# Layer-1 attention pipeline: reordering of the tensor, vector and scalar engines' work within each score step

A Trainium2 kernel in raw Bass, reviewed for correctness before it was run.

## The reference

~~~python
import numpy as np
import jax
import jax.numpy as jnp
def _softmax(x, axis=-1):
    return jax.nn.softmax(x, axis=axis)
def _gelu(x):
    return jax.nn.gelu(x, approximate=True)
def _silu(x):
    return jax.nn.silu(x)
def _sigmoid(x):
    return jax.nn.sigmoid(x)
def _layernorm(x, axis=-1, eps=1e-05):
    m = jnp.mean(x, axis=axis, keepdims=True)
    v = jnp.var(x, axis=axis, keepdims=True)
    return (x - m) / jnp.sqrt(v + eps)
def _scatter_add(tgt, idx, src, axis=0):
    return tgt.at[idx].add(src)
def _segment_sum(src, seg, n):
    return jax.ops.segment_sum(src, seg, n)
kernel_name = 'mk_recurrent_d2_jaxref_r8_880052'
def setup_inputs(seed: int=0):
    np.random.seed(seed)
    _w = jnp.asarray
    def _L0_attn_setup():
        import math
        import jax, jax.numpy as jnp
        import numpy as np
        H = 32
        NOPE = 64
        ROPE = 64
        VD = 128
        QHD = NOPE + ROPE
        KVR = 32
        EPS = 1e-06
        def _yarn_cos_sin(seq_len, dim=ROPE, base=10000.0, factor=128.0, beta_fast=32.0, beta_slow=1.0, orig_max=1024, mscale=1.0, mscale_all_dim=1.0):
            def corr_dim(r):
                return dim * math.log(orig_max / (r * 2 * math.pi)) / (2 * math.log(base))
            low = max(math.floor(corr_dim(beta_fast)), 0)
            high = min(math.ceil(corr_dim(beta_slow)), dim - 1)
            hi = high + 0.001 if low == high else float(high)
            ramp = np.clip((np.arange(dim // 2, dtype=np.float32) - low) / (hi - low), 0.0, 1.0)
            inv_freq_mask = 1.0 - ramp
            freq_extra = 1.0 / base ** (np.arange(0, dim, 2, dtype=np.float32) / dim)
            freq_inter = freq_extra / factor
            inv_freq = freq_inter * (1.0 - inv_freq_mask) + freq_extra * inv_freq_mask
            t = np.arange(seq_len, dtype=np.float32)
            freqs = np.outer(t, inv_freq)
            emb = np.concatenate([freqs, freqs], axis=-1)
            def gm(s, m):
                return 1.0 if s <= 1 else 0.1 * m * math.log(s) + 1.0
            ms = gm(factor, mscale) / gm(factor, mscale_all_dim)
            return (jnp.asarray(np.cos(emb) * ms), jnp.asarray(np.sin(emb) * ms))
        def _rmsnorm(x, w, eps=EPS):
            var = jnp.mean(jnp.square(x), axis=-1, keepdims=True)
            return x * jax.lax.rsqrt(var + eps) * w
        def _deinterleave(x):
            d = x.shape[-1]
            x = x.reshape(*x.shape[:-1], d // 2, 2)
            return jnp.concatenate([x[..., 0], x[..., 1]], axis=-1)
        def _rotate_half(x):
            d = x.shape[-1] // 2
            return jnp.concatenate([-x[..., d:], x[..., :d]], axis=-1)
        def _apply_rope(x, cos, sin):
            return x * cos + _rotate_half(x) * sin
        key = jax.random.key(seed)
        ks = jax.random.split(key, 6)
        B, S, D = (1, 256, 512)
        std = 0.02
        return {'x': jax.random.normal(ks[0], (B, S, D), dtype=jnp.float32), 'wq_a': jax.random.normal(ks[1], (128, D), dtype=jnp.float32) * std, 'q_a_ln_w': jnp.ones((128,), dtype=jnp.float32), 'wq_b': jax.random.normal(ks[2], (H * QHD, 128), dtype=jnp.float32) * std, 'wkv_a': jax.random.normal(ks[3], (KVR + ROPE, D), dtype=jnp.float32) * std, 'kv_a_ln_w': jnp.ones((KVR,), dtype=jnp.float32), 'wkv_b': jax.random.normal(ks[4], (H * (NOPE + VD), KVR), dtype=jnp.float32) * std, 'wo': jax.random.normal(ks[5], (D, H * VD), dtype=jnp.float32) * std}
    _L0_attn_in = _L0_attn_setup()
    def _L0_ffn_setup():
        import jax, jax.numpy as jnp
        import numpy as np
        IMAGE_START_POS = 34
        Q_START = IMAGE_START_POS + 72 + 1
        Q_END = -1
        LORA_ALPHA = 32
        LORA_RANK = 16
        SCALING = LORA_ALPHA / LORA_RANK
        key = jax.random.key(seed)
        ks = jax.random.split(key, 7)
        B_, S, D, O, E, R = (4, 256, 512, 512, 8, LORA_RANK)
        s = 0.02
        return {'x': jax.random.normal(ks[0], (B_, S, D), jnp.float32), 'W': jax.random.normal(ks[1], (O, D), jnp.float32) * s, 'b': jax.random.normal(ks[2], (O,), jnp.float32) * s, 'A': jax.random.normal(ks[3], (E, R, D), jnp.float32) * s, 'B': jax.random.normal(ks[4], (E, O, R), jnp.float32) * s, 'router_W': jax.random.normal(ks[5], (E, D), jnp.float32) * s, 'router_b': jax.random.normal(ks[6], (E,), jnp.float32) * s}
    _L0_ffn_in = _L0_ffn_setup()
    def _L1_attn_setup():
        import jax, jax.numpy as jnp
        import numpy as np
        B, C, L = (64, 64, 512)
        key = jax.random.key(seed)
        x = jax.random.normal(key, (B, C, L), dtype=jnp.float32)
        return {'x': x}
    _L1_attn_in = _L1_attn_setup()
    def _L1_ffn_setup():
        import jax, jax.numpy as jnp
        import numpy as np
        H, F, E, K = (512, 800, 8, 2)
        B, S = (1, 64)
        key = jax.random.key(seed)
        k0, k1, k2, k3, k4 = jax.random.split(key, 5)
        x = jax.random.normal(k0, (B, S, H), dtype=jnp.float32)
        gate_w = jax.random.normal(k1, (E, H), dtype=jnp.float32) * 0.02
        w1 = jax.random.normal(k2, (E, F, H), dtype=jnp.float32) * 0.02
        w3 = jax.random.normal(k3, (E, F, H), dtype=jnp.float32) * 0.02
        w2 = jax.random.normal(k4, (E, H, F), dtype=jnp.float32) * 0.02
        return {'x': x, 'gate_w': gate_w, 'w1': w1, 'w2': w2, 'w3': w3}
    _L1_ffn_in = _L1_ffn_setup()
    _d = {'L0_attn_x': _L0_attn_in['x'], 'L0_attn_wq_a': _L0_attn_in['wq_a'], 'L0_attn_q_a_ln_w': _L0_attn_in['q_a_ln_w'], 'L0_attn_wq_b': _L0_attn_in['wq_b'], 'L0_attn_wkv_a': _L0_attn_in['wkv_a'], 'L0_attn_kv_a_ln_w': _L0_attn_in['kv_a_ln_w'], 'L0_attn_wkv_b': _L0_attn_in['wkv_b'], 'L0_attn_wo': _L0_attn_in['wo'], 'L0_ffn_W': _L0_ffn_in['W'], 'L0_ffn_b': _L0_ffn_in['b'], 'L0_ffn_A': _L0_ffn_in['A'], 'L0_ffn_B': _L0_ffn_in['B'], 'L0_ffn_router_W': _L0_ffn_in['router_W'], 'L0_ffn_router_b': _L0_ffn_in['router_b'], 'L1_ffn_gate_w': _L1_ffn_in['gate_w'], 'L1_ffn_w1': _L1_ffn_in['w1'], 'L1_ffn_w2': _L1_ffn_in['w2'], 'L1_ffn_w3': _L1_ffn_in['w3']}
    _x0 = _d['L0_attn_x']
    _d['L0_attn_x'] = jax.random.normal(jax.random.fold_in(jax.random.key(seed), 1), (8, 256, 512), dtype=_x0.dtype)
    del _x0
    return _d
def reference(L0_attn_x, L0_attn_wq_a, L0_attn_q_a_ln_w, L0_attn_wq_b, L0_attn_wkv_a, L0_attn_kv_a_ln_w, L0_attn_wkv_b, L0_attn_wo, L0_ffn_W, L0_ffn_b, L0_ffn_A, L0_ffn_B, L0_ffn_router_W, L0_ffn_router_b, L1_ffn_gate_w, L1_ffn_w1, L1_ffn_w2, L1_ffn_w3):
    def _L0_attn_ref(x, wq_a, q_a_ln_w, wq_b, wkv_a, kv_a_ln_w, wkv_b, wo):
        import math
        import jax, jax.numpy as jnp
        import numpy as np
        H = 32
        NOPE = 64
        ROPE = 64
        VD = 128
        QHD = NOPE + ROPE
        KVR = 32
        EPS = 1e-06
        def _yarn_cos_sin(seq_len, dim=ROPE, base=10000.0, factor=128.0, beta_fast=32.0, beta_slow=1.0, orig_max=1024, mscale=1.0, mscale_all_dim=1.0):
            def corr_dim(r):
                return dim * math.log(orig_max / (r * 2 * math.pi)) / (2 * math.log(base))
            low = max(math.floor(corr_dim(beta_fast)), 0)
            high = min(math.ceil(corr_dim(beta_slow)), dim - 1)
            hi = high + 0.001 if low == high else float(high)
            ramp = np.clip((np.arange(dim // 2, dtype=np.float32) - low) / (hi - low), 0.0, 1.0)
            inv_freq_mask = 1.0 - ramp
            freq_extra = 1.0 / base ** (np.arange(0, dim, 2, dtype=np.float32) / dim)
            freq_inter = freq_extra / factor
            inv_freq = freq_inter * (1.0 - inv_freq_mask) + freq_extra * inv_freq_mask
            t = np.arange(seq_len, dtype=np.float32)
            freqs = np.outer(t, inv_freq)
            emb = np.concatenate([freqs, freqs], axis=-1)
            def gm(s, m):
                return 1.0 if s <= 1 else 0.1 * m * math.log(s) + 1.0
            ms = gm(factor, mscale) / gm(factor, mscale_all_dim)
            return (jnp.asarray(np.cos(emb) * ms), jnp.asarray(np.sin(emb) * ms))
        def _rmsnorm(x, w, eps=EPS):
            var = jnp.mean(jnp.square(x), axis=-1, keepdims=True)
            return x * jax.lax.rsqrt(var + eps) * w
        def _deinterleave(x):
            d = x.shape[-1]
            x = x.reshape(*x.shape[:-1], d // 2, 2)
            return jnp.concatenate([x[..., 0], x[..., 1]], axis=-1)
        def _rotate_half(x):
            d = x.shape[-1] // 2
            return jnp.concatenate([-x[..., d:], x[..., :d]], axis=-1)
        def _apply_rope(x, cos, sin):
            return x * cos + _rotate_half(x) * sin
        B, S, D = x.shape
        m = 0.1 * 1.0 * math.log(128.0) + 1.0
        softmax_scale = QHD ** (-0.5) * m * m
        q = _rmsnorm(x @ wq_a.T, q_a_ln_w) @ wq_b.T
        q = q.reshape(B, S, H, QHD)
        q_nope, q_pe = (q[..., :NOPE], q[..., NOPE:])
        ckv_kpe = x @ wkv_a.T
        ckv, k_pe = (ckv_kpe[..., :KVR], ckv_kpe[..., KVR:])
        kv = _rmsnorm(ckv, kv_a_ln_w) @ wkv_b.T
        kv = kv.reshape(B, S, H, NOPE + VD)
        k_nope, v = (kv[..., :NOPE], kv[..., NOPE:])
        cos, sin = _yarn_cos_sin(S)
        q_pe = _apply_rope(_deinterleave(q_pe), cos[None, :, None, :], sin[None, :, None, :])
        k_pe = _apply_rope(_deinterleave(k_pe), cos[None, :, :], sin[None, :, :])
        q_full = jnp.concatenate([q_nope, q_pe], axis=-1)
        k_full = jnp.concatenate([k_nope, jnp.broadcast_to(k_pe[:, :, None, :], (B, S, H, ROPE))], axis=-1)
        scores = jnp.einsum('bqhd,bkhd->bhqk', q_full, k_full) * softmax_scale
        causal = jnp.tril(jnp.ones((S, S), dtype=bool))
        scores = jnp.where(causal[None, None], scores, jnp.finfo(scores.dtype).min)
        attn = jax.nn.softmax(scores, axis=-1)
        out = jnp.einsum('bhqk,bkhd->bqhd', attn, v).reshape(B, S, H * VD)
        return out @ wo.T
    def _L0_ffn_ref(x, W, b, A, B, router_W, router_b):
        import jax, jax.numpy as jnp
        import numpy as np
        IMAGE_START_POS = 34
        Q_START = IMAGE_START_POS + 72 + 1
        Q_END = -1
        LORA_ALPHA = 32
        LORA_RANK = 16
        SCALING = LORA_ALPHA / LORA_RANK
        x_q = x[:, Q_START:Q_END, :]
        q = x_q.mean(axis=1)
        logits = q @ router_W.T + router_b
        routing = jax.nn.softmax(logits, axis=-1)
        base = x @ W.T + b
        t = jnp.einsum('bsd,erd->bser', x, A)
        lora = jnp.einsum('bser,eor,be->bso', t, B, routing) * SCALING
        return base + lora
    def _L1_attn_ref(x):
        import jax, jax.numpy as jnp
        import numpy as np
        B, C, L = (64, 64, 512)
        b, c, l = x.shape
        q = jnp.transpose(x, (2, 0, 1))
        scale = jnp.asarray(c, x.dtype) ** 0.5
        scores = jnp.einsum('lnc,lmc->lnm', q, q) / scale
        prob = jax.nn.softmax(scores, axis=-1)
        msg = jnp.einsum('lnm,lmc->lnc', prob, q)
        return x + jnp.transpose(msg, (1, 2, 0))
    def _L1_ffn_ref(x, gate_w, w1, w2, w3):
        import jax, jax.numpy as jnp
        import numpy as np
        H, F, E, K = (512, 800, 8, 2)
        B, S = (1, 64)
        b, s, h = x.shape
        xt = x.reshape(-1, h)
        T = xt.shape[0]
        logits = xt @ gate_w.T
        probs = jax.nn.softmax(logits, axis=-1)
        top_vals, top_idx = jax.lax.top_k(probs, K)
        top_vals = top_vals / jnp.sum(top_vals, axis=-1, keepdims=True)
        w_full = jnp.zeros((T, E), dtype=xt.dtype).at[jnp.arange(T)[:, None], top_idx].add(top_vals)
        h1 = jnp.einsum('th,efh->tef', xt, w1)
        h3 = jnp.einsum('th,efh->tef', xt, w3)
        act = jax.nn.silu(h1) * h3
        expert_out = jnp.einsum('tef,ehf->teh', act, w2)
        y = jnp.einsum('te,teh->th', w_full, expert_out)
        return y.reshape(b, s, h)
    x = L0_attn_x
    xn = _layernorm(x, axis=-1)
    s = _L0_attn_ref(xn, L0_attn_wq_a, L0_attn_q_a_ln_w, L0_attn_wq_b, L0_attn_wkv_a, L0_attn_kv_a_ln_w, L0_attn_wkv_b, L0_attn_wo)
    g = _silu(_L0_ffn_ref(xn, L0_ffn_W, L0_ffn_b, L0_ffn_A, L0_ffn_B, L0_ffn_router_W, L0_ffn_router_b))
    x = x + s * g
    xn = _layernorm(x, axis=-1)
    s = _L1_attn_ref(xn)
    g = _silu(_L1_ffn_ref(xn, L1_ffn_gate_w, L1_ffn_w1, L1_ffn_w2, L1_ffn_w3))
    x = x + s * g
    return x
_drawn_inputs = setup_inputs
def setup_inputs(seed=0):
    import zlib
    import numpy as np
    out = dict(_drawn_inputs(seed))
    spreads = {'L0_attn_q_a_ln_w': (1.0, 0.6), 'L0_attn_kv_a_ln_w': (1.0, 0.6)}
    factors = {'L0_attn_wq_a': 8.0,
     'L0_attn_wq_b': 8.0,
     'L0_attn_wkv_a': 6.703,
     'L0_attn_wkv_b': 6.364,
     'L0_attn_wo': 7.035,
     'L0_ffn_W': 7.728,
     'L0_ffn_b': 8.0,
     'L0_ffn_A': 8.0,
     'L0_ffn_B': 8.0,
     'L0_ffn_router_W': 8.0,
     'L0_ffn_router_b': 8.0,
     'L1_ffn_gate_w': 8.0,
     'L1_ffn_w1': 8.0,
     'L1_ffn_w2': 8.0,
     'L1_ffn_w3': 8.0}
    for name, (base, spread) in spreads.items():
        noise = np.random.default_rng([zlib.crc32(name.encode()), seed]).standard_normal(out[name].shape)
        drawn = base * np.exp(spread * noise) if base else spread * noise
        out[name] = jnp.asarray(drawn.astype(out[name].dtype))
    for name, factor in factors.items():
        out[name] = (out[name] * factor).astype(out[name].dtype)
    return out
~~~

## The kernel before

This version passed the check below.

Parts that the change does not touch are left out, as marked.

~~~python
import math
from contextlib import ExitStack
import numpy as np
import concourse.bass as bass
from concourse import mybir
F32 = mybir.dt.float32
F32R = mybir.dt.float32r
BF16 = mybir.dt.bfloat16
I32 = mybir.dt.int32
ALU = mybir.AluOpType
ACT = mybir.ActivationFunctionType
AX = mybir.AxisListType
ds = bass.ds
P = 128
NB, SEQ, D = 8, 256, 512
NT = NB * SEQ // P
KT_PER_D = D // P
H, NOPE, ROPE, VD, KVR, QR = 32, 64, 64, 128, 32, 128
KC = ROPE + KVR
QKW = QR + KC
NE, RANK = 8, 16
E, FF = 8, 800
FT = FF // P
FR = FF - FT * P
MSCALE = 0.1 * math.log(128.0) + 1.0
SCALE = (NOPE + ROPE) ** -0.5 * MSCALE * MSCALE
LORA_SCALE = 2.0
MEAN_FROM, MEAN_TO = 107, 255
LN_EPS, RMS_EPS = 1e-5, 1e-6
BIG = -1.0e30
HIGH, LOW = 0, 1
PASSES = ((HIGH, HIGH), (HIGH, LOW), (LOW, HIGH))
NBLK = 2 * NB * SEQ // P + E - 1
PT_RING = 8
CONSTS = {}
# ... lines 36 to 40 left out
NCONST = _at
LAYER1_AT, LAYER2_AT = CONSTS["causal"][0], CONSTS["same_l"][0]
W13 = KT_PER_D * 2 * FF
SLOT = W13 + (FT + 1) * D
CHUNK = 2 * FF
CHUNKS = ([(k * 2 * FF, P, 2 * FF) for k in range(KT_PER_D)] +
          [(W13 + t * D, P, FT // 2 * D) for t in (0, FT // 2)] + [(W13 + FT * D, 3 * FR, D)])
REST_LOW = slice(0, FR)
REST_ALOW = slice(2 * FR, 3 * FR)
def shape_constants():
# ... lines 51 to 75 left out
    put("earlier_e", np.tile((e[None, :] < e[:, None]).reshape(1, -1), (P, 1)))
    put("tile_starts", np.tile([-1] + [P * k for k in range(1, 16)], (P, 1)))
    put("block_ids", np.tile(np.arange(NBLK), (P, 1)))
# ... lines 79 to 90 left out
def build(nc, a, out):
    with ExitStack() as ctx:
        s = Stages(nc, ctx, a, out)
        def sb(scope, name, shape, dt=F32):
            return scope.enter_context(nc.sbuf_tensor(name, shape, dt))
# ... lines 96 to 107 left out
        s.bank = [ctx.enter_context(nc.psum_tensor(f"bank{i}", [P, 1024], F32)) for i in range(4)]
        s.x1 = nc.dram_tensor("x_after_layer1", [NB * SEQ, D], F32, kind="Internal").ap()
        s.gates = nc.dram_tensor("gates", [NB * SEQ, D], F32, kind="Internal").ap()
        s.gates_stored = s.sem("gates_stored")
        s.messages = nc.dram_tensor("layer2_attention", [NB * SEQ, D], F32, kind="Internal").ap()
        s.xs = nc.dram_tensor("rows_by_expert", [NBLK * P, D], F32, kind="Internal").ap()
        s.ys = nc.dram_tensor("results_by_row", [NBLK * P, D], F32, kind="Internal").ap()
# ... lines 115 to 148 left out
class Stages:
# ... lines 150 to 153 left out
    def psum(self, i):
        return self.bank[i // 2][:, 512 * (i % 2):512 * (i % 2) + 512]
    def const(self, name, pattern=None, **k):
        at, n = CONSTS[name]
        v = self.C[:, at - self.C_from:at - self.C_from + n]
        return v.rearrange(pattern, **k) if pattern else v
    def sem(self, name):
        return self.ctx.enter_context(self.nc.semaphore(name))
# ... lines 162 to 172 left out
def first_projections(s):
# ... lines 174 to 184 left out
    W = s.carve(KT_PER_D, D)
    A = s.carve(KT_PER_D, P)
    B = s.carve(D)
# ... lines 188 to 199 left out
    GROUPS = ((0, 1), (1, 3), (3, 6), (6, 11), (11, 16))
# ... lines 201 to 215 left out
    with nc.Block() as block:
# ... lines 217 to 249 left out
        def _(act):
# ... lines 251 to 266 left out
            def fold_leaves(i):
                act.wait_ge(foldo, i + 1)
                nc.scalar.activation(s.Wo[:, HIGH, i], psum(6 + i % 2), ACT.Copy).then_inc(foldo_out, 1)
            junks = Chain(act, junk_done)
            turn_out(0)
            for t in range(NT):
                if t + 1 < NT:
                    turn_out(t + 1)
                if t == 2:
                    act.wait_ge(rope_in, 16)
                    nc.scalar.activation(wq[:, HIGH, :, 0:ROPE], rope_raw, ACT.Copy).then_inc(rope_high, 1)
                act.wait_ge(qka_out, t + 1)
                if t:
# ... lines 280 to 292 left out
        def _(dve):
# ... lines 294 to 299 left out
            for g, (t0, t1) in enumerate(GROUPS):
# ... lines 301 to 306 left out
                step.wait()
                v.tensor_scalar(mv[:, q, 1], mv[:, q, 1], LN_EPS, None, ALU.add).then_inc(var_ready, 1)
                if g + 1 < len(GROUPS):
                    statistics(g + 1)
                dve.wait_ge(std_ready, g + 1)
                rsqrt_refined(v, step, rs[:, q], tmp[:, q], mv[:, q, 1])
                for t in range(t0, t1):
                    v.tensor_scalar(XN[:, t], X[:, t], mv[:, t, 0:1], rs[:, t:t + 1], ALU.subtract,
                                    ALU.mult).then_inc(xn_ready, 1)
            dve.wait_ge(consts_in, 48)
            v.tensor_copy(s.identb[:, :], ident)
            v.tensor_copy(s.maskb[:, :], const("causal"))
            for g in range(2):
                dve.wait_ge(foldq_out, g + 1)
                v.tensor_tensor(wq[:, LOW, 16 * g:16 * g + 16, ROPE:KC], psum(4 + g).rearrange("p (h c) -> p h c", h=16),
                                wq[:, HIGH, 16 * g:16 * g + 16, ROPE:KC], ALU.subtract).then_inc(foldq_low, 1)
            def fold_rest(i):
                dve.wait_ge(foldo_out, i + 1)
                v.tensor_tensor(s.Wo[:, LOW, i], psum(6 + i % 2), s.Wo[:, HIGH, i], ALU.subtract).then_inc(foldo_low, 1)
            dve.wait_ge(means, 1)
            v.tensor_copy(qm[0:NB], psum(6)[0:NB]).then_inc(means_out, 1)
# ... lines 328 to 331 left out
            step.then(v.tensor_reduce(m8[0:NB], lg[0:NB], AX.X, ALU.max))
            v.tensor_scalar(m8[0:NB], m8[0:NB], -1.0, None, ALU.mult).then_inc(logits_out, 2)
            dve.wait_ge(exps, 1)
            step.then(v.reciprocal(sm8[0:NB], sm8[0:NB]))
            step.then(v.tensor_scalar(lg[0:NB], ex[0:NB], sm8[0:NB], LORA_SCALE, ALU.mult, ALU.mult))
            v.tensor_copy(rexp[0:NB], lg[0:NB].unsqueeze(2).broadcast_to([NB, NE, RANK])).then_inc(rexp_ready, 1)
# ... lines 338 to 340 left out
            for t in range(NT):
                ps = psum(2 + t % 2)
                dve.wait_ge(lo_done, t + 1)
                if t >= 2:
                    dve.wait_ge(gate_done, t - 1)
                v.tensor_scalar(tT[:, t % 2], ps[:, 256:256 + P], rt[:, t // 2:t // 2 + 1], None,
                                ALU.mult).then_inc(tT_ready, 1)
                v.tensor_copy(s.QKA[:, t], ps[:, 0:QKW]).then_inc(qka_out, 1)
                if t == 3:
                    dve.wait_ge(rope_high, 1)
                    v.tensor_tensor(wq[:, LOW, :, 0:ROPE], rope_raw, wq[:, HIGH, :, 0:ROPE],
                                    ALU.subtract).then_inc(foldq_low, 1)
                dve.wait_ge(gate_done, t + 1)
                v.tensor_tensor(XN[:, t], psum(4 + t % 2), bias, ALU.add).then_inc(gate_out, 1)
# ... lines 355 to 428 left out
def rsqrt_refined(v, step, r, root, x):
    step.then(v.reciprocal(r, root))
    step.then(v.tensor_tensor(root, r, r, ALU.mult))
    step.then(v.tensor_tensor(root, root, x, ALU.mult))
    step.then(v.tensor_scalar(root, root, -0.5, 1.5, ALU.mult, ALU.add))
    step.then(v.tensor_tensor(r, r, root, ALU.mult))
def normalise_latents(s):
    nc, sem, psum, const, ident = s.nc, s.sem, s.psum, s.const, s.ident
    QKA = s.QKA
# ... lines 438 to 449 left out
    with nc.Block() as block:
# ... lines 451 to 459 left out
        def _(dve):
# ... lines 461 to 471 left out
            for g in range(4):
                dve.wait_ge(tq, 4 + g + 1)
                v.tensor_scalar(s.KT[0:KC, 512 * g:512 * g + 512], psum(4 + g)[0:KC], SCALE, None, ALU.mult)
        @block.gpsimd
        def _(pool):
# ... lines 477 to 508 left out
def attention(s):
    nc, sem, psum, const, ident = s.nc, s.sem, s.psum, s.const, s.ident
    X = s.X
    s.at = s.keep
    QT = s.carve(2, H, P)
    Pr = s.carve(4, 4, SEQ)
    PT = s.PT
    OT = s.OT
# ... lines 517 to 521 left out
    qs, Wq = s.qs, s.Wq
    nb, sm, rs = s.carve(2, 4), s.carve(2, 4), s.carve(2, 4)
    st, mv = s.carve(6), s.carve(2)
    half = ROPE // 2
    cos = const("cos", "p (k c) -> p k c", k=2)
    sin = const("sin", "p (k c) -> p k c", k=2)
    (scored, bias_ready, expd, summed, normed, chunk_done, roped, q_added, q_turned, q_out, p_turned, p_out,
     k1_turned, k1_out, pv_done, o_out, proj_done, proj_used, x_done, q_staged, q_low, v_staged, x_summed,
     stats_done, o_low) = (sem(n) for n in (
         "scored", "bias_ready", "expd", "summed", "normed", "chunk_done", "roped", "q_added", "q_turned",
         "q_out", "p_turned", "p_out", "k1_turned", "k1_out", "pv_done", "o_out", "proj_done", "proj_used",
         "x_done", "q_staged", "q_low", "v_staged", "x_summed",
         "stats_done", "o_low"))
    gate_in = [sem(f"gate_in{i}") for i in range(2)]
    LAST = NB - 1
    PRO = 8
    def scores_bank(m):
        return s.bank[m % 2]
    def k1_before(m):
        return m - 1 if m < 2 else max(0, m - 9)
    def kw(m):
        return P if m % 16 < 8 else SEQ
    def pt_slot(m, kt):
        return m % 8 if m < 8 else (m % 4) * 2 + kt
    def heads(m):
        u = m % 8
        return [4 * (4 * (u // 4) + ii) + u % 4 for ii in range(4)]
    class PE:
        def __init__(self, pe):
            self.pe = pe
        def chunk(self, b, m, n):
            pe = self.pe
            qt = (m // 8 + 1) % 2
            pe.wait_ge(chunk_free := roped, n + PRO) if not (isinstance(n, int) and n + PRO <= 0) else None
            if m % 8 == 0:
                pe.wait_ge(q_low, 1 if m < 0 else b * 2 + (2 if m == 0 else 3))
            u = m % 8
            for i, (of_q, of_w) in enumerate(PASSES):
# ... lines 560 to 562 left out
        def turn_q(self, b, m, n):
            pe = self.pe
            pe.wait_ge(q_added, n + PRO)
            if not (isinstance(n, int) and n + PRO <= 1):
                pe.wait_ge(q_out, n + PRO - 1)
            if m >= 0 and not (isinstance(b, int) and b == 0 and k1_before(m) <= 0):
                pe.wait_ge(k1_out, b * 8 + k1_before(m))
            for hh in range(4):
                last = nc.tensor.transpose(psum(4)[0:KC, P * hh:P * hh + P], qtok[:, (m - 1) % 2, hh], ident)
            last.then_inc(q_turned, 1)
        def score(self, b, m, n):
            pe = self.pe
            qt, u = m // 8, m % 8
            pe.wait_ge(q_out, b * 16 + 8 * qt + 4 * (u // 4 + 1))
            if not (isinstance(n, int) and n < 2):
                pe.wait_ge(expd, n - 1)
            w = kw(m)
            ps = scores_bank(m)
            for hh, h in enumerate(heads(m)):
                nc.tensor.matmul(ps[:, w * hh:w * hh + w], QT[0:KC, qt, h], s.KT[0:KC, ds(b * SEQ, w)],
                                 start=True, stop=False, skip_group_check=True)
                last = nc.tensor.matmul(ps[:, w * (hh + 1) - P:w * (hh + 1)], s.identb[:, :], s.maskb[:, :],
                                        start=False, stop=True, skip_group_check=True)
            last.then_inc(scored, 1)
        def turn_p(self, m, n, kt):
            pe = self.pe
            pe.wait_ge(normed, n + 1)
            if kt == 0 and not (isinstance(n, int) and n < 1):
                pe.wait_ge(p_out, n)
            for hh in range(4):
                last = nc.tensor.transpose(psum(5 - kt)[:, P * hh:P * hh + P],
                                           Pr[:, m % 4, hh, P * kt:P * kt + P], ident)
            last.then_inc(k1_turned if kt else p_turned, 1)
        def values(self, b, g, n):
            pe = self.pe
            last_m = 4 * g + 3
            pe.wait_ge(p_out, n + 1)
            if kw(last_m) == SEQ:
                pe.wait_ge(k1_out, b * 8 + (last_m - 8) + 1)
            if not (isinstance(n, int) and n < 4):
                pe.wait_ge(o_low, b * 4 + g)
            if g == 0:
                pe.wait_ge(v_staged, b + 1)
            tiles = kw(last_m) // P
            for kt in range(tiles):
                for j in range(4):
                    last = nc.tensor.matmul(psum(7)[32 * j:32 * j + 32], cks[:, kt], PT[:, pt_slot(4 * g + j, kt)],
                                            start=(kt == 0), stop=(kt == tiles - 1))
            last.then_inc(pv_done, 1)
        def project(self, b, qt):
            pe = self.pe
            pe.wait_ge(o_low, b * 4 + 2 * qt + 2)
            for p, (of_o, of_w) in enumerate(PASSES):
                for i in range(8):
                    last = nc.tensor.matmul(psum(6), OT[:, of_o, P * i:P * i + P], s.Wo[:, of_w, i],
                                            start=(p == 0 and i == 0), stop=(p == 2 and i == 7))
            last.then_inc(proj_done, 1)
    def last_entry(b):
        return isinstance(b, int) and b >= LAST
    def chunk_here(b, m, live):
        return live and not (last_entry(b) and m >= 8)
    def chunk_turned(b, m, live):
        return live and not (last_entry(b) and m >= 9)
    def chunks_before(b, m, n, live):
        return n + PRO if not last_entry(b) or (b == LAST and m <= 8) else 16 * NB
    def parts(b, m, first):
        def behind(lag):
            if m - lag >= 0:
                return b, m - lag
            return None if first else (b - 1, m - lag + 16)
        return behind
    def pe_step(pe, b, m, first=False, live=True):
        n = b * 16 + m
        w = PE(pe)
        behind = parts(b, m, first)
        if m in (5, 13) and not (first and m == 5) or (not live and m == 3):
            bb, qt = (b - 1, 1) if m in (5, 3) else (b, 0)
            pe.wait_ge(roped, chunks_before(b, m, n, live))
            w.project(bb, qt)
        if live:
            w.score(b, m, n)
            if chunk_here(b, m, live):
                if m in (5, 13) and not (first and m == 5):
                    pe.wait_ge(proj_used, b * 2 if m == 5 else b * 2 + 1)
                w.chunk(b, m, n)
        three = behind(3)
        if three and (live or m < 3) and three[1] % 4 == 3:
            w.values(three[0], three[1] // 4, n - 3)
        two = behind(2)
        if two and (live or m < 2):
            if kw(two[1]) == SEQ:
                if last_entry(b) and (b > LAST or m > 10):
                    pe.wait_ge(k1_out, two[0] * 8 + two[1] - 8)
                else:
                    pe.wait_ge(q_out, min(n + PRO - 1, 16 * NB) if last_entry(b) else n + PRO - 1)
                w.turn_p(two[1], n - 2, 1)
            w.turn_p(two[1], n - 2, 0)
        if chunk_turned(b, m, live):
            w.turn_q(b, m, n)
    def dve_step(dve, b, m, first=False, live=True):
        v = nc.vector
        n = b * 16 + m
        behind = parts(b, m, first)
        if m == 3 and live:
            if not first:
                dve.wait_ge(pv_done, b * 4)
            v.tensor_copy(cks, s.KR[:, ds(b * 2, 2), ROPE:KC]).then_inc(v_staged, 1)
        tile = None
        if m in (5, 13) and not (first and m == 5) or (not live and m == 3):
            tile = b * 2 - 1 if m in (5, 3) else b * 2
            dve.wait_ge(proj_done, tile + 1)
            if not (isinstance(tile, int) and tile == 0):
                dve.wait_ge(x_done, tile)
                dve.wait_ge(stats_done, tile * 3)
            dve.wait_ge(gate_in[0 if m == 13 else 1], b * 16 + 16 if m == 13 else b * 16)
            v.tensor_tensor(x_new, psum(6), gate[:, 0 if m == 13 else 1], ALU.mult).then_inc(proj_used, 1)
            dve.wait_ge(proj_used, tile + 1)
            v.tensor_tensor(x_new, X[:, ds(tile, 1)].rearrange("p t n -> p (t n)"), x_new, ALU.add).then_inc(x_summed, 1)
        if live:
            par, w = m % 2, kw(m)
            dve.wait_ge(scored, n + 1)
            v.tensor_reduce(nb[:, par], scores_bank(m)[:, 0:4 * w].rearrange("p (h k) -> p h k", h=4), AX.X,
                            ALU.max, negate=True).then_inc(bias_ready, 1)
            if chunk_here(b, m, live):
                rope(dve, b, m, n)
            if m in (1, 9) and not last_entry(b):
                tile = b * 2 + (2 if m == 1 else 3)
                dve.wait_ge(q_staged, tile + 1)
                v.tensor_tensor(qs[:, LOW, m // 9], s.QAT[:, ds(tile, 1)].rearrange("p t n -> p (t n)"),
                                qs[:, HIGH, m // 9], ALU.subtract).then_inc(q_low, 1)
                tile = None
        one = behind(1)
        if one and (live or m < 1):
            dve.wait_ge(expd, n)
            if not (isinstance(n, int) and n < 3):
                dve.wait_ge(normed, n - 2)
            v.reciprocal(rs[:, one[1] % 2], sm[:, one[1] % 2]).then_inc(summed, 1)
        two = behind(2)
        if two and (live or m < 2):
            dve.wait_ge(p_turned, n - 1)
            v.tensor_copy(PT[:, pt_slot(two[1], 0)], psum(5)).then_inc(p_out, 1)
        three = behind(3)
        if three and (live or m < 3) and three[1] % 4 == 3:
            dve.wait_ge(o_out, three[0] * 4 + three[1] // 4 + 1)
            half_of = slice(4 * P * (three[1] // 4 % 2), 4 * P * (three[1] // 4 % 2 + 1))
            v.tensor_tensor(OT[:, LOW, half_of], psum(7), OT[:, HIGH, half_of], ALU.subtract).then_inc(o_low, 1)
        if tile is not None:
            dve.wait_ge(x_summed, tile + 1)
            v.bn_stats(st, x_new).then_inc(stats_done, 1)
            dve.wait_ge(stats_done, tile * 3 + 1)
            dve.nop(nofuse=True)
            v.bn_aggr(mv, st).then_inc(stats_done, 1)
            dve.wait_ge(stats_done, tile * 3 + 2)
            v.tensor_copy(s.mv[:, ds(tile, 1)].rearrange("p t n -> p (t n)"), mv).then_inc(stats_done, 1)
    def rope(dve, b, m, n):
        v = nc.vector
        par, k = m % 2, (m // 8 + 1) % 2
        q = psum(6)[:, 0:4 * KC].rearrange("p (h c) -> p h c", h=4)
        dve.wait_ge(chunk_done, n + PRO + 1)
        if not (isinstance(n, int) and n + PRO < 2):
            dve.wait_ge(q_turned, n + PRO - 1)
        def over_h(table):
            return table.unsqueeze(1).broadcast_to([P, 4, table.shape[-1]])
        v.tensor_tensor(qtok[:, par], q, over_h(cos[:, k]), ALU.mult)
        v.tensor_tensor(qrot[:, par, :, 0:half], q[:, :, half:ROPE], over_h(sin[:, k, 0:half]), ALU.mult)
        v.tensor_tensor(qrot[:, par, :, half:ROPE], q[:, :, 0:half], over_h(sin[:, k, half:ROPE]),
                        ALU.mult).then_inc(roped, 1)
    def act_step(act, b, m, first=False, live=True):
        sc = nc.scalar
        n = b * 16 + m
        behind = parts(b, m, first)
        two = behind(2)
        if two and (live or m < 2) and kw(two[1]) == SEQ:
            act.wait_ge(k1_turned, two[0] * 8 + two[1] - 8 + 1)
            sc.activation(PT[:, pt_slot(two[1], 1)], psum(4), ACT.Copy).then_inc(k1_out, 1)
        if live:
            if m == 1 and not last_entry(b):
                act.wait_ge(chunk_done, b * 16 + PRO)
                sc.activation(qs[:, HIGH, 0], s.QAT[:, ds(b * 2 + 2, 1)].rearrange("p t n -> p (t n)"),
                              ACT.Copy).then_inc(q_staged, 1)
            if m == 9 and not last_entry(b):
                act.wait_ge(chunk_done, b * 16 + PRO + 8)
                sc.activation(qs[:, HIGH, 1], s.QAT[:, ds(b * 2 + 3, 1)].rearrange("p t n -> p (t n)"),
                              ACT.Copy).then_inc(q_staged, 1)
            par, w = m % 2, kw(m)
            act.wait_ge(bias_ready, n + 1)
            for hh in range(4):
                last = sc.activation(Pr[:, m % 4, hh, 0:w], scores_bank(m)[:, w * hh:w * hh + w], ACT.Exp,
                                     bias=nb[:, par, hh:hh + 1], accum_out=sm[:, par, hh:hh + 1])
            last.then_inc(expd, 1)
            if chunk_turned(b, m, live):
                q_leaves(act, m, n)
        three = behind(3)
        if three and (live or m < 3) and three[1] % 4 == 3:
            act.wait_ge(pv_done, three[0] * 4 + three[1] // 4 + 1)
            hf = three[1] // 4 % 2
            sc.activation(OT[:, HIGH, 4 * P * hf:4 * P * hf + 4 * P], psum(7), ACT.Copy).then_inc(o_out, 1)
        if m in (5, 13) and not (first and m == 5) or (not live and m == 3):
            tile = b * 2 - 1 if m in (5, 3) else b * 2
            act.wait_ge(x_summed, tile + 1)
            nc.scalar.activation(X[:, ds(tile, 1)].rearrange("p t n -> p (t n)"), x_new, ACT.Copy).then_inc(x_done, 1)
    def q_leaves(act, m, n):
        act.wait_ge(q_turned, n + PRO)
        qt, u = ((m - 1) // 8 + 1) % 2, (m - 1) % 8
        nc.scalar.activation(QT[0:KC, qt, 4 * u:4 * u + 4], psum(4)[0:KC].rearrange("p (h q) -> p h q", h=4),
                             ACT.Copy).then_inc(q_out, 1)
    def pool_step(pool, b, m, first=False, live=True):
        g = nc.gpsimd
        n = b * 16 + m
        one = parts(b, m, first)(1)
        if one and (live or m < 1):
            pool.wait_ge(summed, n)
            w = kw(one[1])
            pr = Pr[:, one[1] % 4, :, 0:w]
            g.tensor_tensor(pr, pr, rs[:, one[1] % 2].unsqueeze(2).broadcast_to([P, 4, w]), ALU.mult).then_inc(normed, 1)
        if chunk_here(b, m, live):
            q_sum(pool, m, n)
    def q_sum(pool, m, n):
        pool.wait_ge(roped, n + PRO + 1)
        q = qtok[:, m % 2, :, 0:ROPE]
        nc.gpsimd.tensor_tensor(q, q, qrot[:, m % 2], ALU.add).then_inc(q_added, 1)
    def whole(eng, step):
        for m in range(16):
            step(eng, 0, m, first=True)
        with eng.Fori(1, LAST) as b:
            for m in range(16):
                step(eng, b, m)
        for m in range(16):
            step(eng, LAST, m)
        for m in range(4):
            step(eng, NB, m, live=False)
    with nc.Block() as block:
        @block.tensor
        def _(pe):
            w = PE(pe)
            for m in range(-8, 0):
                w.chunk(0, m, m)
# ... lines 800 to 803 left out
        def _(dve):
            for t in range(2):
                dve.wait_ge(q_staged, t + 1)
                nc.vector.tensor_tensor(qs[:, LOW, t], s.QAT[:, t], qs[:, HIGH, t], ALU.subtract).then_inc(q_low, 1)
            for m in range(-8, 0):
                rope(dve, 0, m, m)
            whole(dve, dve_step)
        @block.scalar
        def _(act):
            for t in range(2):
                nc.scalar.activation(qs[:, HIGH, t], s.QAT[:, t], ACT.Copy).then_inc(q_staged, 1)
            for m in range(-7, 0):
                q_leaves(act, m, m)
            whole(act, act_step)
        @block.gpsimd
# ... lines 819 to 850 left out
def low_of(s, c, raw, at0):
    high, low = parts_of(s, c, at0)
    if c == len(CHUNKS) - 1:
        raw, high = raw[REST_LOW], high[REST_LOW]
        low = high
    return s.nc.gpsimd.tensor_tensor(low, raw, high, ALU.subtract)
def across_batch(s):
    nc, sem, psum, const, ident = s.nc, s.sem, s.psum, s.const, s.ident
    X = s.X
    XP = s.carve(2, D, NB)
    XT = s.carve(2, KT_PER_D, 512)
    result = s.result[:, :].rearrange("p (r t c) -> p r t c", r=2, t=NT)
    mv, rs, root = s.mv, s.carve(NT), s.carve(NT)
    g1 = s.carve(KT_PER_D, E)
    zeros = s.carve(D)
# ... lines 866 to 870 left out
    LT = s.carve(NT * P)
# ... lines 872 to 881 left out
    pr, pt, xg = s.carve(3, 4, P), s.carve(2, 4, P), s.carve(3, 2, 4, P)
    mx, nb, sm, rc = s.carve(2, 4), s.carve(2, 4), s.carve(2, 4), s.carve(2, 4)
    ROUNDS = 8
    INV = 1.0 / math.sqrt(SEQ)
# ... lines 886 to 895 left out
    with nc.Block() as block:
        @block.sync
        def _(sp):
# ... lines 899 to 903 left out
            for c, (at, rows, n) in enumerate(CHUNKS):
                bring_chunk(sp, s, 0, c, s.raw0[:, at:at + n]).then_inc(s.raw0_in, 16)
            for two in range(ROUNDS // 2):
                sp.wait_ge(a_added, 4 * (two + 1))
                sp.dma_start(s.messages[:, P * two:P * two + P].rearrange("(t p) h -> p t h", p=P),
                             result[:, two % 2]).then_inc(s.messages_stored[two], 16)
        @block.gpsimd
        def _(pool):
# ... lines 912 to 919 left out
            for t in range(NT):
                for k in range(2):
                    nc.gpsimd.indirect_dma_start(
                        out=xs, out_offset=bass.IndirectOffsetOnAxis(ap=s.slots[:, t, k:k + 1], axis=0),
                        in_=X[:, t], in_offset=None).then_inc(sorted_, 16)
            pool.wait_ge(sorted_, 16 * 2 * NT)
        @block.scalar
        def _(act):
# ... lines 928 to 952 left out
            for r in range(ROUNDS + 2):
                if r >= 2:
                    bring_p(r - 2)
                if r < ROUNDS:
                    act.wait_ge(a_bias, r + 1)
                    for g in range(4):
                        last = sc.activation(pr[:, r % 3, g], psum(2 + r % 2)[:, P * g:P * g + P], ACT.Exp,
                                             bias=nb[:, r % 2, g:g + 1], scale=INV, accum_out=sm[:, r % 2, g:g + 1])
                    last.then_inc(a_exp, 1)
                    bring_x(r)
        @block.vector
        def _(dve):
            v = nc.vector
            step = Chain(dve, dv)
            by_entry = result.rearrange("p r (b k) c -> p r b k c", k=2)
            v.tensor_scalar(mv[:, :, 1], mv[:, :, 1], LN_EPS, None, ALU.add).then_inc(var_ready, 1)
            dve.wait_ge(std_ready, 1)
            rsqrt_refined(v, step, rs, root, mv[:, :, 1])
            dve.wait_ge(s.x1_stored, 16 * NT)
            for t in range(NT):
                v.tensor_scalar(X[:, t], X[:, t], mv[:, t, 0:1], rs[:, t:t + 1], ALU.subtract,
                                ALU.mult).then_inc(xn_ready, 1)
            dve.wait_ge(consts2_in, 16)
# ... lines 976 to 979 left out
            step.then(v.tensor_reduce(top, p, AX.X, ALU.max))
            v.tensor_tensor(p, p, top.unsqueeze(2).broadcast_to([P, NT, E]), ALU.subtract).then_inc(p_ex, 1)
            dve.wait_ge(p_exd, 1)
            step.then(v.tensor_reduce(sums, p, AX.X, ALU.add))
            step.then(v.reciprocal(sums, sums))
            step.then(v.tensor_tensor(p, p, sums.unsqueeze(2).broadcast_to([P, NT, E]), ALU.mult))
            other = p.unsqueeze(2).broadcast_to([P, NT, E, E])
# ... lines 987 to 992 left out
            step.then(v.tensor_reduce(rank, big1, AX.X, ALU.add))
            v.tensor_scalar(chosen, rank, 2.0, None, ALU.is_lt).then_inc(chosen_ready, 1)
            step(v.tensor_scalar(first, rank, 0.0, None, ALU.is_equal))
            step.then(v.tensor_scalar(second, rank, 1.0, None, ALU.is_equal))
            small1, small2 = big1[:, :, 0], big2[:, :, 0]
            step(v.tensor_tensor(small1, first, p, ALU.mult))
# ... lines 999 to 1001 left out
            step.then(v.tensor_tensor(sums, vals[:, :, 0], vals[:, :, 1], ALU.add))
            step.then(v.reciprocal(sums, sums))
            step.then(v.tensor_tensor(s.gatew, vals, sums.unsqueeze(2).broadcast_to([P, NT, 2]), ALU.mult))
            dve.wait_ge(counted, 1)
# ... lines 1006 to 1011 left out
            step.then(v.tensor_reduce(starts, before_e, AX.X, ALU.add))
            step.then(v.tensor_scalar(row_starts, starts, float(P), None, ALU.mult))
            step.then(v.tensor_tensor(within, counts[:, 0:NT], row_starts.unsqueeze(1).broadcast_to([P, NT, E]), ALU.add))
            step(v.tensor_tensor(small1, first, within, ALU.mult))
# ... lines 1016 to 1019 left out
            for r in range(ROUNDS + 3):
# ... lines 1021 to 1030 left out
                if r < ROUNDS:
# ... lines 1032 to 1034 left out
                    dve.wait_ge(a_maxed, r + 1)
                    v.tensor_scalar(nb[:, r % 2], mx[:, r % 2], -INV, None, ALU.mult).then_inc(a_bias, 1)
                    dve.wait_ge(a_xt, 2 * r + 2)
                    if r >= 3:
                        dve.wait_ge(a_msg, 2 * (r - 2))
                    v.tensor_copy(xg[:, r % 3, 1], psum(5).rearrange("p (g c) -> p g c", g=4)).then_inc(a_xt_v, 1)
                    dve.wait_ge(a_exp, r + 1)
                    v.reciprocal(rc[:, r % 2], sm[:, r % 2]).then_inc(a_recip, 1)
                    dve.wait_ge(a_recip, r + 1)
                    v.tensor_tensor(pr[:, r % 3], pr[:, r % 3], rc[:, r % 2].unsqueeze(2).broadcast_to([P, 4, P]),
# ... lines 1045 to 1049 left out
            step(v.tensor_scalar(s.ready_at, of_block, float(len(CHUNKS)), 1.0, ALU.mult, ALU.add))
            step.then(v.tensor_scalar(odd, of_block, 1.0, None, ALU.is_equal))
            for k in (3.0, 5.0, 7.0):
                step.then(v.scalar_tensor_tensor(out=odd, in0=of_block, scalar=k, in1=odd, op0=ALU.is_equal,
                                                 op1=ALU.add))
            step(v.tensor_scalar(s.slot_at, odd, 2.0 * SLOT, None, ALU.mult))
        @block.tensor
        def _(pe):
# ... lines 1058 to 1103 left out
            def turn_x(r):
                for k in range(2):
                    if r:
                        pe.wait_ge(a_xt_v if k else a_xt_a, r)
                    for g in range(4):
                        last = tr(psum(4 + k)[:, P * g:P * g + P], by_group[:, k, 4 * r + g], ident)
                    last.then_inc(a_xt, 1)
            def turn_p(r):
                pe.wait_ge(a_norm, r + 1)
                if r:
# ... lines 1114 to 1142 left out
def experts(s):
# ... lines 1144 to 1149 left out
    HF = FF // 2
# ... lines 1151 to 1159 left out
    NCH = len(CHUNKS)
    with nc.Block() as block:
# ... lines 1162 to 1226 left out
        def _(act):
            sc = nc.scalar
            def rows(b, par):
                act.wait_ge(x_turned, b + 1)
                sc.activation(xgT[:, par, HIGH], psum(4), ACT.Copy).then_inc(x_high, 1)
            def silu(b, par, hf):
                act.wait_ge(h_done, b * 2 + hf + 1)
                sc.activation(act_[:, par, HF * hf:HF * hf + HF], psum(2 * hf)[:, 0:HF], ACT.Silu).then_inc(silu_out, 1)
            def turned(b):
                act.wait_ge(a_turned, b)
                sc.activation(actT[:, HIGH, 0:4 * P], psum(5), ACT.Copy).then_inc(a_high, 1)
            def result(b, par, early):
                act.wait_ge(y_done, b + 1)
                if not early:
                    act.wait_ge(y_in[1 - par], b * 8 - 8 if par == 1 else b * 8 - 16)
                sc.activation(y[:, 1 - par], psum(7), ACT.Copy).then_inc(y_out, 1)
                act.wait_ge(y_out, b)
# ... lines 1244 to 1254 left out
            for c, (at, n_rows, n) in enumerate(CHUNKS):
                if c == KT_PER_D:
                    rows(0, 0)
                sc.activation(parts_of(s, c, 0)[HIGH], s.raw0[0:n_rows, at:at + n], ACT.Copy).then_inc(first_high, 1)
            step(0, 0, first=True)
            step(1, 1, early=True)
# ... lines 1261 to 1269 left out
        def _(dve):
            v = nc.vector
            def rows(b, par):
                dve.wait_ge(x_high, b + 1)
                v.tensor_tensor(xgT[:, par, LOW], psum(4), xgT[:, par, HIGH], ALU.subtract).then_inc(x_low, 1)
            def multiply(b, par, hf):
                dve.wait_ge(silu_out, b * 2 + hf + 1)
# ... lines 1277 to 1284 left out
            def turned(b):
                dve.wait_ge(a_turned, b)
                v.tensor_copy(actT[:, HIGH, 4 * P:6 * P], psum(6)[:, 0:2 * P]).then_inc(a_high_v, 1)
                v.tensor_copy(actT[0:3 * FR, HIGH, 6 * P:7 * P], psum(6)[0:3 * FR, 2 * P:3 * P]).then_inc(a_high_v, 1)
                dve.wait_ge(a_high, b)
                v.tensor_tensor(actT[:, LOW, 0:4 * P], psum(5), actT[:, HIGH, 0:4 * P], ALU.subtract).then_inc(a_low, 1)
                dve.wait_ge(a_high_v, b * 2)
                v.tensor_tensor(actT[:, LOW, 4 * P:6 * P], psum(6)[:, 0:2 * P], actT[:, HIGH, 4 * P:6 * P],
                                ALU.subtract).then_inc(a_low, 1)
                v.tensor_tensor(actT[REST_ALOW, HIGH, 6 * P:7 * P], psum(6)[REST_ALOW, 2 * P:3 * P],
                                actT[REST_ALOW, HIGH, 6 * P:7 * P], ALU.subtract).then_inc(a_low, 1)
            def step(b, par, last=False):
                multiply(b, par, 0)
# ... lines 1298 to 1302 left out
            for c in (0, 2, 3):
                at, _, n = CHUNKS[c]
                high, low = parts_of(s, c, 0)
                dve.wait_ge(first_high, c + 1)
                v.tensor_tensor(low, s.raw0[:, at:at + n], high, ALU.subtract).then_inc(first_low, 1)
            rows(0, 0)
            multiply(0, 0, 0)
# ... lines 1310 to 1318 left out
        def _(pe):
            mm, tr = nc.tensor.matmul, nc.tensor.transpose
            def turn_rows(b, par):
                pe.wait_ge(x_in[par], b * 8 + 16 if par == 0 else b * 8 + 8)
                if not (isinstance(b, int) and b == 0):
                    pe.wait_ge(x_low, b)
# ... lines 1325 to 1327 left out
            def up(b, par, off, hf):
                pe.wait_ge(x_high, b + 1)
                pe.wait_ge(x_low, b + 1)
                if not (isinstance(b, int) and b == 0):
                    pe.wait_ge(act_ready, b * 3 - (0 if hf else 2))
                for w in range(2):
                    for i, (of_x, of_w) in enumerate(PASSES):
# ... lines 1335 to 1391 left out
def combine(s):
    nc, sem, X, S = s.nc, s.sem, s.kept[:, 0], s.kept[:, 1]
    DEEP = 5
# ... lines 1395 to 1446 left out
ROPE_ORDER = np.concatenate([np.arange(0, ROPE, 2), np.arange(1, ROPE, 2)])
def lay_out(i):
# ... lines 1449 to 1455 left out
    r = {
# ... lines 1457 to 1473 left out
        "w2_rest": np.tile(f("L1_ffn_w2").transpose(0, 2, 1)[:, FT * P:], (1, 3, 1)),
    }
    return {k: np.ascontiguousarray(v) for k, v in r.items()}
def kernel(**inputs):
# ... lines 1478 to 1481 left out
    aps = {k: nc.dram_tensor(k, v.shape, mybir.dt.from_np(v.dtype), kind="ExternalInput").ap()
           for k, v in arrays.items()}
    out = nc.dram_tensor("out", (NB * SEQ, D), F32, kind="ExternalOutput").ap()
# ... lines 1485 to 1488 left out
~~~

## The change

The change shortens the critical path of the software-pipelined attention loop. The tensor engine transposes the second key tile of the probabilities directly after the scores, so the scalar engine can copy it out while the query chunk and the value products run. The vector engine takes the reciprocal of the softmax sums at the start of a step and computes the low part of the attention output one step later. The scalar engine copies the turned queries out between the second and third exponentials, which frees their PSUM bank sooner.

~~~diff
--- before.py
+++ after.py
@@ -638,32 +638,51 @@
         if m in (5, 13) and not (first and m == 5) or (not live and m == 3):
             bb, qt = (b - 1, 1) if m in (5, 3) else (b, 0)
             pe.wait_ge(roped, chunks_before(b, m, n, live))
             w.project(bb, qt)
+        two = behind(2)
+        two = two if two and (live or m < 2) else None
+        def turn_second_keys():
+            if two and kw(two[1]) == SEQ:
+                if last_entry(b) and (b > LAST or m > 10):
+                    pe.wait_ge(k1_out, two[0] * 8 + two[1] - 8)
+                else:
+                    pe.wait_ge(q_out, min(n + PRO - 1, 16 * NB) if last_entry(b) else n + PRO - 1)
+                w.turn_p(two[1], n - 2, 1)
         if live:
             w.score(b, m, n)
+            turn_second_keys()
             if chunk_here(b, m, live):
                 if m in (5, 13) and not (first and m == 5):
                     pe.wait_ge(proj_used, b * 2 if m == 5 else b * 2 + 1)
                 w.chunk(b, m, n)
         three = behind(3)
         if three and (live or m < 3) and three[1] % 4 == 3:
             w.values(three[0], three[1] // 4, n - 3)
-        two = behind(2)
-        if two and (live or m < 2):
-            if kw(two[1]) == SEQ:
-                if last_entry(b) and (b > LAST or m > 10):
-                    pe.wait_ge(k1_out, two[0] * 8 + two[1] - 8)
-                else:
-                    pe.wait_ge(q_out, min(n + PRO - 1, 16 * NB) if last_entry(b) else n + PRO - 1)
-                w.turn_p(two[1], n - 2, 1)
+        if not live:
+            turn_second_keys()
+        if two:
             w.turn_p(two[1], n - 2, 0)
         if chunk_turned(b, m, live):
             w.turn_q(b, m, n)
     def dve_step(dve, b, m, first=False, live=True):
         v = nc.vector
         n = b * 16 + m
         behind = parts(b, m, first)
+        def low_parts():
+            four = behind(4)
+            if four and four[1] % 4 == 3:
+                dve.wait_ge(o_out, four[0] * 4 + four[1] // 4 + 1)
+                half_of = slice(4 * P * (four[1] // 4 % 2), 4 * P * (four[1] // 4 % 2 + 1))
+                v.tensor_tensor(OT[:, LOW, half_of], psum(7), OT[:, HIGH, half_of], ALU.subtract).then_inc(o_low, 1)
+        one = behind(1)
+        if one and (live or m < 1):
+            dve.wait_ge(expd, n)
+            if not (isinstance(n, int) and n < 3):
+                dve.wait_ge(normed, n - 2)
+            v.reciprocal(rs[:, one[1] % 2], sm[:, one[1] % 2]).then_inc(summed, 1)
+        if not live:
+            low_parts()
         if m == 3 and live:
             if not first:
                 dve.wait_ge(pv_done, b * 4)
             v.tensor_copy(cks, s.KR[:, ds(b * 2, 2), ROPE:KC]).then_inc(v_staged, 1)
@@ -690,23 +709,14 @@
                 dve.wait_ge(q_staged, tile + 1)
                 v.tensor_tensor(qs[:, LOW, m // 9], s.QAT[:, ds(tile, 1)].rearrange("p t n -> p (t n)"),
                                 qs[:, HIGH, m // 9], ALU.subtract).then_inc(q_low, 1)
                 tile = None
-        one = behind(1)
-        if one and (live or m < 1):
-            dve.wait_ge(expd, n)
-            if not (isinstance(n, int) and n < 3):
-                dve.wait_ge(normed, n - 2)
-            v.reciprocal(rs[:, one[1] % 2], sm[:, one[1] % 2]).then_inc(summed, 1)
+        if live:
+            low_parts()
         two = behind(2)
         if two and (live or m < 2):
             dve.wait_ge(p_turned, n - 1)
             v.tensor_copy(PT[:, pt_slot(two[1], 0)], psum(5)).then_inc(p_out, 1)
-        three = behind(3)
-        if three and (live or m < 3) and three[1] % 4 == 3:
-            dve.wait_ge(o_out, three[0] * 4 + three[1] // 4 + 1)
-            half_of = slice(4 * P * (three[1] // 4 % 2), 4 * P * (three[1] // 4 % 2 + 1))
-            v.tensor_tensor(OT[:, LOW, half_of], psum(7), OT[:, HIGH, half_of], ALU.subtract).then_inc(o_low, 1)
         if tile is not None:
             dve.wait_ge(x_summed, tile + 1)
             v.bn_stats(st, x_new).then_inc(stats_done, 1)
             dve.wait_ge(stats_done, tile * 3 + 1)
@@ -746,13 +756,13 @@
                               ACT.Copy).then_inc(q_staged, 1)
             par, w = m % 2, kw(m)
             act.wait_ge(bias_ready, n + 1)
             for hh in range(4):
+                if hh == 2 and chunk_turned(b, m, live):
+                    q_leaves(act, m, n)
                 last = sc.activation(Pr[:, m % 4, hh, 0:w], scores_bank(m)[:, w * hh:w * hh + w], ACT.Exp,
                                      bias=nb[:, par, hh:hh + 1], accum_out=sm[:, par, hh:hh + 1])
             last.then_inc(expd, 1)
-            if chunk_turned(b, m, live):
-                q_leaves(act, m, n)
         three = behind(3)
         if three and (live or m < 3) and three[1] % 4 == 3:
             act.wait_ge(pv_done, three[0] * 4 + three[1] // 4 + 1)
             hf = three[1] // 4 % 2
~~~

## The check

The check is the build for the chip, then a run in the instruction-level simulator with its race detector on. The run must end, and the outputs must be finite and agree with the reference within bounds. The ways it can end:

A. it passes
B. a data race: two accesses to the same memory (SBUF, PSUM or DRAM) that nothing orders, a PSUM bank conflict among them
C. a semaphore race: a wait that different increments can meet, or an increment or clear that is not ordered with a wait and can change what the wait sees
D. deadlock or hang: instructions wait on each other for ever, whether the build finds the cycle, the simulator stops, or the run times out
E. NaN or inf turns up in an output or on the way
F. wrong values: finite, but they differ from the reference by more than the check allows
G. a read of memory that was never written or still holds another tile's data, or an access out of bounds
H. the build refuses the kernel: no space, an operand or instruction that the hardware rules do not allow, or a check of the builder such as low-precision accumulation
I. the chip stops the program with an error

## The review, before the run

Notation: n = 16b + m. The step at n scores chunk m, normalises chunk m-1, turns chunk m-2, and takes the values of a group of four at lag 3.

**PT ring (least trust).** `pt_slot` is `m % 8 if m < 8 else (m % 4) * 2 + kt`.
- Chunks 8..11 fill all eight slots, and chunks 12..15 fill the same eight again. Chunk 8 with kt=1 is slot 1, and chunk 12 with kt=1 is slot 1.
- The scalar engine writes the kt=1 slots: `act.wait_ge(k1_turned, ...)`, then `sc.activation(PT[:, pt_slot(two[1], 1)], psum(4), ACT.Copy)`. The tensor engine reads them in `values`.
- Nothing explicit guards the reuse. Before the change, `values` came ahead of `w.turn_p(two[1], n - 2, 1)` in the PE stream. Matmuls complete in program order (the Trainium skill, "TensorE: Matmul & The Clock Gate"), so `k1_turned` implied that `values` had finished reading.
- Now `turn_second_keys()` runs straight after `w.score`, ahead of `w.chunk` and `w.values`.

At m=14, `three` is chunk 11, so PE issues `values` for g=2, which reads `PT[:, pt_slot(8 + j, kt)]`, slots 0..7. In the same step `two` is chunk 12, whose second-key transpose now increments `k1_turned` to 8b+5 first. ACT step 14 begins by waiting for exactly 8b+5, then overwrites slot 1.

`values` itself waits for `p_out` ≥ n-2, `k1_out` ≥ 8b+4 and `o_low` ≥ 4b+2, none of which holds back the fifth copy. ACT meets no other wait before the write that implies `values` is done. The write and the read of slot 1 are therefore unordered, first at b=0, m=14 and then in every entry. PE still has a whole chunk and the kt=0 products to run before reading slot 1, so the overwrite can also win and corrupt the result.

Other groups are safe.
- g=0 has no second-key turn in its step.
- g=1 at m=10 reads slots 4..7 while chunk 8 writes slot 1.
- g=3 runs at m=2 of the next entry, where chunk 0 has no kt=1.
- The kt=0 copies on DVE still wait for `p_turned`, which follows `values`.

**psum(4).** The early transpose waits for `q_out` ≥ n+7, which ACT reaches in step n-1 (at m=10 of the last entry the wait is capped at 128, which ACT reaches in step n-2). In the last entry past m=10 it waits for the previous `k1_out`. Where second keys are turned, `turn_q` waits for `k1_out` ≥ 8b+m-9 (8b+m-1 at m=0 and m=1), which includes this step's copy. Safe.

**psum(7), OT and o_low.**
- Low parts move from step 4g+6 to 4g+7. The next `values` is at 4g+10 and waits for `o_low` ≥ 4b+g.
- `project` at m=13 needs 4b+2, reached at m=11. At m=5 it needs 4b, reached at m=3.
- In the drain, `low_parts()` at m=3 precedes the wait for `proj_done`, so it cannot deadlock.
- The low write of group 2 follows `o_out`, hence `pv_done`, hence the projection at m=13. Safe.

**Deadlock.**
- DVE step n now opens on `expd` ≥ n, from ACT step n-1. That needs `q_turned` ≥ n+7 from PE step n-1.
- PE step n-1 needs `roped`, `q_added`, `normed` and `p_out` only from DVE and Pool step n-2 or earlier, plus ACT's `k1_out` copy at the start of step n-1. At m=5 and 13 it also needs DVE's same-step `proj_used`, which waits only on `proj_done` and earlier work.
- The early transpose needs `normed` ≥ n-1, from Pool step n-1, fed by the reciprocal at the start of DVE step n-1. No cycle.

**rs, sm, nb, Pr.** The reciprocal still waits for `normed` ≥ n-2, and `expd` still follows all four exponentials. Pr has four slots, read by PE step n+2 before chunk n+4's scores. Safe.

**QT.** `q_leaves` writes the other query tile, or chunk u=7 at m=0 and m=8, and waits for `q_turned`. Its new place between exponentials changes no ordering PE relies on.

**Semaphores.** Each one in the changed code has one incrementing engine and unchanged totals. No shape, dtype or arithmetic changes.

Chances: A 4%, B 87%, C 2%, D 3%, E 0.5%, F 2%, G 1%, H 0.3%, I 0.2%.
Forecast: B.

## The result

The version failed with a data race.

~~~text
RaceCondition: Single-core race (core 0)
WRITE(probs_t) without proper synchronization with prior op READ(probs_t) which is PE instruction #771, but this WRITE is only synchronized with PE instructions through #763.
Prior Instruction I-1744 :  PE Matmult out=[dt.float32@bank3_set+512:[[1024, 32], [1, 512]]] in=[dt.float32@probs_t_set+512:[[4096, 128], [1, 512]], dt.float32@room_set+19264:[[20640, 128], [1, 32]]] start_tensor_calc=False stop_tensor_calc=True tile_size=(128, 32) tile_position=(0, 0) 
Current Instruction I-4004 : ACT Activation wait:S[k1_turned]>=5 out=[dt.float32@probs_t_set+512:[[4096, 128], [1, 512]]] in=[dt.float32@bank2_set:[[1024, 128], [1, 512]], 0, 1, 0] func=ActivationFunctionType.Copy  update:S[k1_out]++1
~~~

## The repair

A later version passed the same check. Against the failing version:

~~~diff
--- before.py
+++ after.py
@@ -642,29 +642,32 @@
         two = behind(2)
         two = two if two and (live or m < 2) else None
         def turn_second_keys():
             if two and kw(two[1]) == SEQ:
                 if last_entry(b) and (b > LAST or m > 10):
                     pe.wait_ge(k1_out, two[0] * 8 + two[1] - 8)
                 else:
                     pe.wait_ge(q_out, min(n + PRO - 1, 16 * NB) if last_entry(b) else n + PRO - 1)
                 w.turn_p(two[1], n - 2, 1)
+        three = behind(3)
+        def values_here():
+            if three and (live or m < 3) and three[1] % 4 == 3:
+                w.values(three[0], three[1] // 4, n - 3)
         if live:
             w.score(b, m, n)
+            values_here()
             turn_second_keys()
             if chunk_here(b, m, live):
                 if m in (5, 13) and not (first and m == 5):
                     pe.wait_ge(proj_used, b * 2 if m == 5 else b * 2 + 1)
                 w.chunk(b, m, n)
-        three = behind(3)
-        if three and (live or m < 3) and three[1] % 4 == 3:
-            w.values(three[0], three[1] // 4, n - 3)
         if not live:
+            values_here()
             turn_second_keys()
         if two:
             w.turn_p(two[1], n - 2, 0)
         if chunk_turned(b, m, live):
             w.turn_q(b, m, n)
     def dve_step(dve, b, m, first=False, live=True):
         v = nc.vector
         n = b * 16 + m
         behind = parts(b, m, first)
~~~

## Which parts matter

Each of these was run through the same check:

- only the part of the repair at lines 651 to 653 (from `if live:`) of the failing version: failed with a data race, as before

## Why

**Which access the message names.** The write has the wait `S[k1_turned]>=5`, takes its input from `bank2_set` (`psum(4)`) and writes `probs_t_set+512` over 512 columns. This is `sc.activation(PT[:, pt_slot(two[1], 1)], psum(4), ACT.Copy)`. Its wait is `two[0] * 8 + two[1] - 8 + 1`; with entry 0 a value of 5 gives chunk 12, so ACT is at m=14. `pt_slot(12, 1)` is (12 % 4) * 2 + 1 = 1, and slot 1 begins at column 512.

The read is a matmul into `bank3_set+512` (`psum(7)`) on its first 32 partitions, so j=0. It has start False and stop True, so kt=1. Its moving operand is slot 1, and `pt_slot(8, 1)` is also 1. It is therefore the first kt=1 product of `values` for group 2, which PE issues at m=14 because `three` is chunk 11.

**Order of events.** In the failing PE step the sequence is `w.score(b, m, n)`, `turn_second_keys()`, `w.chunk(b, m, n)`, `w.values(three[0], three[1] // 4, n - 3)`. The transposes of chunk 12's second keys raise `k1_turned` to 5. ACT begins its step by waiting for exactly that and overwrites slot 1. PE still has the chunk, the four kt=0 products and then the read of slot 1 ahead of it.

The message puts the read at PE #771 and the last ordered PE instruction at #763, a gap of eight. That fits three chunk matmuls, four kt=0 products and the one read. It assumes one matmul per entry of `PASSES`, in a loop body that is left out, and a count that leaves out waits.

Before the change, `values` stood ahead of the second-key transposes in the PE stream. `k1_turned` then implied that the old slots had been read. No other semaphore carried that guarantee.

**What the repair does.** It wraps the products in `values_here()`, calls it directly after `w.score` and before `turn_second_keys()`, and deletes the block after `w.chunk`. The read now precedes the transposes whose increment ACT waits for, and matmuls on PE complete in program order. This restores a real ordering rather than silencing the check, and it keeps the early second-key turn ahead of the chunk.

The run of one part shows that lines 651 to 653 do not suffice. Read as the definition plus the early call, that part leaves the old block in place, so the products would be issued a second time after the transposes. The late read of slot 1 would remain. The second pass would also write `psum(7)` after the first pass's `pv_done` had let ACT read it. Its message is not printed, so which access was reported there is not settled. Deleting the late block belongs to the cure.

The call under `if not live:` has nothing to do with this race. It keeps the last entry's group 3, which runs at m=2 of the drain. There `two` is None, because `live or m < 2` is false, so its order against `turn_second_keys()` does not matter.

The changes to the reciprocal, `low_parts` and `q_leaves` stand unaltered in the version that passed. The loop entries after b=0 have the same pattern by the code, but the printed message shows only entry 0.

## On a chip

By the code it could do harm on a chip: ACT may replace chunk 8's second-key probabilities with chunk 12's before PE reads them, which would give finite but wrong attention for those heads. The Trainium skill, in "Trainium Architecture — The Big Picture", says that engines run in parallel and that unsynchronised access to the same memory is a real hazard. No run on a chip is shown, so which side would win is not settled.

## The review in hindsight

The review was right, down to the slot, the step and the wait value. The deciding step was to compute `pt_slot` for chunks 8 and 12. It then asked what had protected slot 1 before the change, and found only PE program order behind `k1_turned`: "Before the change, `values` came ahead of `w.turn_p(two[1], n - 2, 1)` in the PE stream." It also checked the waits of `values` and found that none delays the copy. It cleared group 1 by its slots, and groups 0 and 3 because no second keys are turned in their steps.

One slip elsewhere: "The next `values` is at 4g+10 and waits for `o_low` ≥ 4b+g" mixes two meanings of g. With g as the group whose low part is written, the next group's wait is 4b+g+1. That is exactly the count which that low part reaches, so the conclusion of safety stands.

## What to carry to other kernels

When instructions on one engine are reordered, list what each semaphore increment implied about the work issued before it, because a wait on another engine may have been guarding a buffer only through that program order. For a ring buffer, compute the slot numbers and find the step in which the last read of a slot and the write that reuses it fall together. A repair that moves the reader must also remove the old reader: here the early call without the deletion still failed.
